# A change to a kernel

A Trainium2 kernel in Tile for eight cores. Each change is traced through the code before it is run; then its result is given, and at the end why.

## The inputs

From the reference program:

~~~python
kernel_name = 'mk_prb_d1_jaxref_r8_7519e2'
~~~

The reference program's inputs, by name, type and shape, before any split over the cores:

~~~text
L0_attn_x: bfloat16 [4, 1024, 128]
L0_attn_rby: bfloat16 [3]
L0_attn_Wq: bfloat16 [128, 128]
L0_attn_bq: bfloat16 [128]
L0_attn_Wk: bfloat16 [128, 128]
L0_attn_bk: bfloat16 [128]
L0_attn_Wv: bfloat16 [128, 128]
L0_attn_bv: bfloat16 [128]
L0_attn_Wo: bfloat16 [128, 128]
L0_attn_bo: bfloat16 [128]
L0_attn_ln_gamma: bfloat16 [128]
L0_attn_ln_beta: bfloat16 [128]
L0_ffn_gate_w: bfloat16 [128, 8]
L0_ffn_gate_b: bfloat16 [8]
L0_ffn_w1: bfloat16 [8, 128, 512]
L0_ffn_b1: bfloat16 [8, 512]
L0_ffn_w2: bfloat16 [8, 512, 128]
L0_ffn_b2: bfloat16 [8, 128]
~~~

## The kernel

This version passes the check below. Lines that stand in the diff are not repeated here, as marked.

~~~python
import math
from contextlib import ExitStack
import ml_dtypes
import numpy as np
import concourse.bass as bass
from concourse import mybir
from concourse.kernels.custom_comms.mesh import tile_mesh_allgather_device
F32 = mybir.dt.float32
BF16 = mybir.dt.bfloat16
I32 = mybir.dt.int32
U32 = mybir.dt.uint32
# ... lines 12 to 24 stand in the diff
    nc = tc.nc
    out = outs[0]
    v, s, g, pe_, sy = nc.vector, nc.scalar, nc.gpsimd, nc.tensor, nc.sync
    x = ins["L0_attn_x"]
    with ExitStack() as ctx:
        P1 = ctx.enter_context(tc.sbuf_pool(name="p1", bufs=1))
        WK = ctx.enter_context(tc.sbuf_pool(name="wk", bufs=2))
        PT = ctx.enter_context(tc.sbuf_pool(name="pt", bufs=4))
        HT = ctx.enter_context(tc.sbuf_pool(name="ht", bufs=3))
        SL = ctx.enter_context(tc.sbuf_pool(name="slow", bufs=1))
        psS = ctx.enter_context(tc.psum_pool(name="psS", bufs=2))
        psA = ctx.enter_context(tc.psum_pool(name="psA", bufs=1))
        psF = ctx.enter_context(tc.psum_pool(name="psF", bufs=3))
        def sb(shape, dt, name):
# ... lines 39 to 206 stand in the diff
            v.tensor_scalar(kb[:], kb[:], 1.0 / 1024.0, None, op0=ALU.mult)
            dk = sb([128, 1024], BF16, "dk")
            v.tensor_scalar(dk[:], KT[:], kb[:], None, op0=ALU.subtract)
            v.tensor_tensor(dk[:], dk[:], dk[:], op=ALU.mult)
            qq = sb([128, 512], BF16, "qq")
            v.tensor_tensor(qq[:], QT[:], QT[:], op=ALU.mult)
            qk = sb([128, 512], BF16, "qk")
            v.tensor_scalar(qk[:], QT[:], kb[:], None, op0=ALU.mult)
            mx = sb([128, 4], F32, "mx")
            yield
            for i, src in enumerate([dk[:, 0:512], dk[:, 512:1024], qq[:], qk[:]]):
                f = fbank()
                pe_.matmul(f[:], bd, src, start=True, stop=True)
                v.tensor_reduce(out=mx[:, i:i + 1], in_=f[:], op=ALU.max, axis=AX.X, apply_absolute_value=(i == 3))
                yield
            v.tensor_tensor(mx[:, 0:1], mx[:, 0:1], mx[:, 1:2], op=ALU.max)
            v.tensor_tensor(mx[:, 0:1], mx[:, 0:1], mx[:, 2:3], op=ALU.mult)
            v.tensor_scalar(mx[:, 0:1], mx[:, 0:1], SPREAD_LIMIT * SPREAD_LIMIT, None, op0=ALU.is_le)
            v.tensor_scalar(mx[:, 3:4], mx[:, 3:4], MEAN_LIMIT, None, op0=ALU.is_le)
            fl = sb([128, 1], BF16, "fl")
            v.tensor_tensor(fl[:], mx[:, 0:1], mx[:, 3:4], op=ALU.mult)
            f = fbank()
# ... lines 229 to 242 stand in the diff
            f = fbank()
            for j in range(4):
                pe_.matmul(f[:, j * 8:j * 8 + 8], xnTo[:, j * 128:(j + 1) * 128], gw[:], start=True, stop=True)
            v.tensor_tensor(lg[:], f[:, 0:32].rearrange("p (j e) -> p j e", e=8),
                            gbias[:].unsqueeze(1).to_broadcast([128, 4, 8]), op=ALU.add)
            for j in range(4):
                m8 = WK.tile([128, 8], F32, name="m8")
                i8 = WK.tile([128, 8], U32, name="i8")
                f8 = WK.tile([128, 2], F32, name="f8")
                mk = WK.tile([128, 8], F32, name="mk")
                v.max(m8[:], lg[:, j])
                v.max_index(i8[:], m8[:], lg[:, j])
                v.tensor_copy(f8[:], i8[:, 0:2])
                v.tensor_scalar(mk[:], io8[:], f8[:, 0:1], None, op0=ALU.is_equal)
                v.scalar_tensor_tensor(mask[:, j], io8[:], f8[:, 1:2], mk[:], op0=ALU.is_equal, op1=ALU.max)
            v.tensor_copy(mpad[:, :, 0:8], mask[:])
            yield
            f = fbank((128, 4, 128), BF16)
            for j in range(4):
                pe_.transpose(f[:, j], mpad[:, j], idb)
            v.tensor_copy(maskT[:].rearrange("p (j q) -> p j q", j=4), f[:])
            f = fbank()
            for j in range(4):
                pe_.matmul(f[:, j * 128:(j + 1) * 128], maskT[:, j * 128:(j + 1) * 128], b2[:], start=True, stop=True)
            v.tensor_tensor(acc[:], acc[:], f[:].rearrange("p (j d) -> p j d", j=4), op=ALU.add)
            yield
            b1f = sb([128, 8, 4], F32, "b1f")
            v.tensor_copy(b1f[:], b1[:])
            for e in range(8):
                h1 = HT.tile([128, 4, 512], BF16, name="h1")
                for c in range(4):
                    f = fbank()
                    pe_.matmul(f[:], w1[:, e].rearrange("p (q c) -> p q c", c=4)[:, :, c], xnTo[:], start=True, stop=True)
                    v.tensor_scalar(h1[:, c], f[:], b1f[:, e, c:c + 1], 0.0, op0=ALU.add, op1=ALU.max)
                    yield
                f = fbank()
                for j in range(4):
                    for c in range(4):
                        pe_.matmul(f[:, j * 128:(j + 1) * 128], h1[:, c, j * 128:(j + 1) * 128], w2[:, e, c],
                                   start=(c == 0), stop=(c == 3))
                    if j < 3:
                        yield
                for j in range(4):
# ... lines 286 to 336 stand in the diff
        rs2 = sb([128, 4], F32, "rs2")
        OT = sb([128, 4, 128], BF16, "OT")
        def project(ci):
            j0, nj = CHUNKS[ci]
            last = ci == len(CHUNKS) - 1
            ot = fbank((128, 4, 128), BF16)
            yp = fbank((128, 4, 128))
            for j in range(nj):
                pe_.matmul(yp[:, j], hbT[:, (j0 + j) * 128:(j0 + j + 1) * 128], idb, start=True, stop=False)
                pe_.transpose(ot[:, j], O[:, j0 + j], idb)
                v.tensor_scalar(OT[:, j0 + j], ot[:, j], cols[:, 2:3], sc[:, 3:4], op0=ALU.add, op1=ALU.mult)
                pe_.matmul(yp[:, j], OT[:, j0 + j], wT[:, 3], start=False, stop=True)
                st2 = WK.tile([128, 6], F32, name="st2")
                v.bn_stats(st2[:], yp[:, j])
                v.bn_aggr(mv2[:, j0 + j], st2[:])
            js = slice(j0, j0 + nj)
            if last:
                s.activation(rs2[:, js], mv2[:, js, 1], ACT.Sqrt, bias=sc[:, 4:5])
            for j in range(nj):
                v.scalar_tensor_tensor(U[:, j0 + j], yp[:, j], mv2[:, j0 + j, 0:1], gam[:], op0=ALU.subtract, op1=ALU.mult)
# ... lines 357 to 363 stand in the diff
            every = sb([128, 8, nj, 128], BF16, "every%d" % ci)
            for j in range(nj):
                v.scalar_tensor_tensor(mine[:, j], U[:, j0 + j], rs2[:, j0 + j:j0 + j + 1], acc[:, j0 + j],
                                       op0=ALU.mult, op1=ALU.add)
            tile_mesh_allgather_device(tc, every[:].rearrange("p r j d -> p r (j d)"), mine[:].rearrange("p j d -> p (j d)"),
                                       "R p f -> S p R f", replica_groups=[list(range(8))])
            sy.dma_start(out=ov[:, 0:4, j0:j0 + nj], in_=every[:, 0:4])
# ... lines 371 to 385 stand in the diff
                    v.tensor_scalar(m[:], m[:], -1.0, None, op0=ALU.mult)
                    for c in range(2):
                        s.activation(pr[:, c * 512:(c + 1) * 512], sps[c][:], ACT.Exp, bias=m[:])
                    prT = SL.tile([128, 8, 128], BF16, name="prT")
                    for c in range(2):
                        tp = fbank((128, 4, 128), BF16)
                        for k in range(4):
                            pe_.transpose(tp[:, k], pr[:, (4 * c + k) * 128:(4 * c + k + 1) * 128], idb)
# ... lines 394 to 403 stand in the diff
                pe_.transpose(tp[:, j], Os[:, j], idb)
            v.tensor_scalar(OsT[:], tp[:], sc[:, 3:4], None, op0=ALU.mult)
# ... lines 406 to 454 stand in the diff
~~~

## The check

Each version is built for the chip and then run in the instruction-level simulator with its race detector on. The run must end, and the outputs must be finite and agree with the reference within bounds. A version can fail by a data race, a semaphore race, a deadlock, NaN or inf, wrong values, a read of memory that it has not written, or a refusal by the build. The simulator fills memory that was never written with NaN and refuses most reads of bytes that still belong to an earlier tile. Tile gives a tile its slot at its first write; tiles of one tag take their slots in the order in which the code first writes them, while other ready work may be reordered; a deadlock over slots is found when the kernel is built. The race detector takes semaphore waits and drains, with what follows from them, as order. Queue order serves between TensorE's matmuls and transposes, except in the row-tile case below; on another engine it does not order a compute instruction's write after an earlier compute instruction's read, whatever the distance. It also counts as data races, when nothing orders them, two engines on one PSUM bank and 32-partition quadrant, reads included; two matmuls from different row tiles of one tiling mode into one bank and quadrant; and two Pool instructions in which different Q7 cores both read or both write the same 16 partitions, the cores being counted from each operand's start partition. A wait on an engine's compute instruction covers its earlier compute instructions. Most reads of SBUF or PSUM bytes last written under another tensor's name are refused, padding included.

## Change 1, to the kernel above

~~~diff
--- before.py
+++ after.py
@@ -12,13 +12,14 @@
 ALU = mybir.AluOpType
 ACT = mybir.ActivationFunctionType
 AX = mybir.AxisListType
+EG = mybir.EngineType
 SHIFT = 35.0
 MEAN_LIMIT = 30.0
 SPREAD_LIMIT = 85.0
 EPS = 1e-5
 MAGIC = 0x5F3759DF
 CHUNKS = [(0, 3), (3, 1)]
-GUARD_AT = 12
+GUARD_AT = 16
 def input_shard_spec():
     return {"L0_attn_x": (("core_a", "core_b"), None, None)}
 def kernel(tc, ins, outs):
@@ -39,168 +40,243 @@
             return P1.tile(shape, dt, name=name)
         def fbank(shape=(128, 512), dt=F32):
             return psF.tile(list(shape), dt, name="f", tag="f")
+        p_idx = np.arange(128)
+        cst = np.zeros((128, 10), dtype=np.float32)
+        cst[:, 0] = 10000.0 ** (-2.0 * (2 * (p_idx // 2)) / 128.0) / (2.0 * math.pi)
+        cst[:, 1] = 768.0 + 0.25 * (p_idx % 2)
+        for i in range(8):
+            cst[:, 2 + i] = ((p_idx // 8) % 8 == i)
+        mats = np.concatenate([np.eye(128), (p_idx[:, None] // 8 == p_idx[None, :] // 8)], axis=1).astype(ml_dtypes.bfloat16)
+        cst_d, mats_d = nc.inline_tensor(cst, name="cst"), nc.inline_tensor(mats, name="mats")
+        own = nc.partition_id() % 2
+        oth = 1 - own
         xt = sb([128, 2, 4, 128], BF16, "xt")
-        xv = x[0].rearrange("(h p j) d -> p h j d", h=2, p=128, j=4)
-        sy.dma_start(out=xt[:, 0], in_=xv[:, 0])
-        s.dma_start(out=xt[:, 1], in_=xv[:, 1])
+        xtf = xt[:].rearrange("p h j d -> p (h j d)")
         rby = sb([128, 3], BF16, "rby")
-        g.dma_start(out=rby[:], in_=ins["L0_attn_rby"][None, :].to_broadcast([128, 3]))
-        p_idx = np.arange(128)
-        cst = np.zeros((128, 18), dtype=np.float32)
-        cst[:, 0] = 10000.0 ** (-2.0 * (2 * (p_idx // 2)) / 128.0) / (2.0 * math.pi)
-        cst[:, 1] = 0.25 * (p_idx % 2)
-        for i in range(16):
-            cst[:, 2 + i] = (p_idx // 8 == i)
-        ct = sb([128, 18], F32, "ct")
-        sy.dma_start(out=ct[:], in_=nc.inline_tensor(cst, name="cst")[:, :])
-        mats = np.concatenate([np.eye(128), (p_idx[:, None] // 8 == p_idx[None, :] // 8)], axis=1).astype(ml_dtypes.bfloat16)
+        ct = sb([128, 10], F32, "ct")
         cm = sb([128, 2, 128], BF16, "cm")
-        sy.dma_start(out=cm[:].rearrange("p a b -> p (a b)"), in_=nc.inline_tensor(mats, name="mats")[:, :])
-        idb, bd = cm[:, 0], cm[:, 1]
         wall = sb([128, 4, 128], BF16, "wall")
-        for i, n in enumerate(["Wk", "Wq", "Wv", "Wo"]):
-            sy.dma_start(out=wall[:, i], in_=ins["L0_attn_" + n][:, :])
-        pos = sb([128, 1024], F32, "pos")
-        g.iota(pos[:].rearrange("p (h j q) -> p h j q", h=2, j=4), pattern=[[512, 2], [1, 4], [4, 128]], base=0,
-               channel_multiplier=0, allow_small_or_imprecise_dtypes=True)
-        rows = sb([128, 128], BF16, "rows")
-        g.memset(rows[:], 0.0)
-        for i, n in enumerate(["bq", "bk", "bv", "bo"]):
-            g.dma_start(out=rows[i:i + 1, :], in_=ins["L0_attn_" + n][None, :])
-        V = sb([128, 8, 16, 9], BF16, "V")
-        g.memset(V[:, :, :, 8:9], 1.0)
-        ones = sb([128, 128], BF16, "ones")
-        g.memset(ones[:], 1.0)
-        io8 = sb([128, 8], F32, "io8")
-        g.iota(io8[:], pattern=[[1, 8]], base=0, channel_multiplier=0, allow_small_or_imprecise_dtypes=True)
-        mpad = sb([128, 4, 128], BF16, "mpad")
-        g.memset(mpad[:], 0.0)
-        b2 = sb([128, 128], BF16, "b2")
-        g.memset(b2[:], 0.0)
+        colb = sb([128, 4], BF16, "colb")
         w1 = sb([128, 8, 512], BF16, "w1")
         w2 = sb([128, 8, 4, 128], BF16, "w2")
-        for q in range(4):
-            sy.dma_start(out=w1[:, 2 * q:2 * q + 2], in_=ins["L0_ffn_w1"][2 * q:2 * q + 2].rearrange("e h f -> h e f"))
-            sy.dma_start(out=w2[:, 2 * q:2 * q + 2], in_=ins["L0_ffn_w2"][2 * q:2 * q + 2].rearrange("e (p c) h -> p e c h", c=4))
         b1 = sb([128, 8, 4], BF16, "b1")
-        with nc.allow_non_contiguous_dma(reason="small bias"):
-            g.dma_start(out=b1[:], in_=ins["L0_ffn_b1"].rearrange("e (p c) -> p e c", c=4))
         gw = sb([128, 8], BF16, "gw")
-        g.dma_start(out=gw[:], in_=ins["L0_ffn_gate_w"][:, :])
         gbias = sb([128, 8], BF16, "gbias")
-        g.dma_start(out=gbias[:], in_=ins["L0_ffn_gate_b"][None, :].to_broadcast([128, 8]))
         gb = sb([128, 2, 128], BF16, "gb")
-        g.dma_start(out=gb[:, 0], in_=ins["L0_attn_ln_gamma"][None, :].to_broadcast([128, 128]))
-        g.dma_start(out=gb[:, 1], in_=ins["L0_attn_ln_beta"][None, :].to_broadcast([128, 128]))
-        g.dma_start(out=b2[0:8, :], in_=ins["L0_ffn_b2"][:, :])
-        own = nc.partition_id() % 2
+        b2 = sb([128, 128], BF16, "b2")
+        pos = sb([128, 512], F32, "pos")
+        V = sb([128, 8, 16, 9], BF16, "V")
+        ones = sb([128, 128], BF16, "ones")
+        io8 = sb([128, 8], F32, "io8")
+        mpad = sb([128, 4, 128], BF16, "mpad")
         sc = sb([128, 8], F32, "sc")
         warm = sb([128, 2], F32, "warm")
-        v.memset(warm[:], 0.0)
-        s.activation(warm[:, 0:1], warm[:, 1:2], ACT.Sin)
-        pm = 0.1 * math.sin(2.0 * math.pi * 0.25)
-        v.tensor_scalar(sc[:, 0:1], rby[:, 2:3], pm, 1.0, op0=ALU.mult, op1=ALU.add)
-        v.reciprocal(sc[:, 0:1], sc[:, 0:1])
-        v.tensor_tensor(sc[:, 0:1], sc[:, 0:1], ct[:, 0:1], op=ALU.mult)
-        u = sb([128, 1024], F32, "u")
-        kk = sb([128, 1024], F32, "kk")
+        u = sb([128, 2, 512], F32, "u")
+        ph = sb([128, 2, 512], I32, "ph")
+        offs = sb([128, 2], F32, "offs")
         peT = sb([128, 1024], BF16, "peT")
-        big = 1.5 * 2.0 ** 23
-        for h in range(2):
-            sl = slice(h * 512, h * 512 + 512)
-            s.activation(u[:, sl], pos[:, sl], ACT.Identity, scale=sc[:, 0:1], bias=ct[:, 1:2])
-            v.tensor_scalar(kk[:, sl], u[:, sl], big, big, op0=ALU.add, op1=ALU.subtract)
-            g.tensor_tensor(u[:, sl], u[:, sl], kk[:, sl], op=ALU.subtract)
-            s.activation(peT[:, sl], u[:, sl], ACT.Sin, scale=6.283185)
-        s.activation(warm[:, 0:1], warm[:, 1:2], ACT.Exp)
-        def rsqrt(dst, var, eps, n, tag):
-            a = WK.tile([128, n], F32, name=tag + "a", tag=tag + "a")
-            na = WK.tile([128, n], F32, name=tag + "n", tag=tag + "n")
-            y = WK.tile([128, n], F32, name=tag + "y", tag=tag + "y")
-            t = WK.tile([128, n], F32, name=tag + "t", tag=tag + "t")
-            v.tensor_scalar(a[:], var, eps, None, op0=ALU.add)
-            v.tensor_scalar(na[:], var, eps, -0.5, op0=ALU.add, op1=ALU.mult)
-            v.tensor_scalar(t[:].bitcast(I32), a[:].bitcast(I32), 1, None, op0=ALU.logical_shift_right)
-            v.tensor_scalar(y[:].bitcast(I32), t[:].bitcast(I32), -1.0, float(MAGIC), op0=ALU.mult, op1=ALU.add)
-            for it in range(2):
-                v.tensor_tensor(t[:], y[:], y[:], op=ALU.mult)
-                v.tensor_tensor(t[:], t[:], na[:], op=ALU.mult)
-                v.scalar_tensor_tensor(dst if it == 1 else y[:], t[:], 1.5, y[:], op0=ALU.add, op1=ALU.mult)
         xn = sb([128, 2, 4, 128], BF16, "xn")
         rstd = sb([128, 8], F32, "rstd")
         nmr = sb([128, 8], F32, "nmr")
         mv = sb([128, 8, 2], F32, "mv")
-        for h in range(2):
-            hs = slice(h * 4, h * 4 + 4)
-            for j in range(4):
-                st = WK.tile([128, 6], F32, name="st%d" % (h * 4 + j))
-                v.bn_stats(st[:], xt[:, h, j])
-                v.bn_aggr(mv[:, h * 4 + j], st[:])
-            rsqrt(rstd[:, hs], mv[:, hs, 1], EPS, 4, "r1%d" % h)
-            v.scalar_tensor_tensor(nmr[:, hs], mv[:, hs, 0], -1.0, rstd[:, hs], op0=ALU.mult, op1=ALU.mult)
-            for j in range(4):
-                i = h * 4 + j
-                if j == 3:
-                    s.activation(xn[:, h, j], xt[:, h, j], ACT.Identity, scale=rstd[:, i:i + 1], bias=nmr[:, i:i + 1])
-                else:
-                    v.tensor_scalar(xn[:, h, j], xt[:, h, j], mv[:, i, 0:1], rstd[:, i:i + 1], op0=ALU.subtract, op1=ALU.mult)
-        v.tensor_scalar(sc[:, 1:2], rby[:, 0:1], 0.1, 1.0, op0=ALU.mult, op1=ALU.add)
-        v.scalar_tensor_tensor(sc[:, 1:2], rby[:, 1:2], 0.05, sc[:, 1:2], op0=ALU.mult, op1=ALU.add)
-        v.scalar_tensor_tensor(sc[:, 1:2], rby[:, 2:3], 0.15, sc[:, 1:2], op0=ALU.mult, op1=ALU.add)
-        tension = abs(1.0 - 1.0)
-        assert tension == 0.0
-        v.tensor_scalar(sc[:, 1:2], sc[:, 1:2], 1.0 / math.sqrt(8.0), None, op0=ALU.mult)
-        hm = ct[:, 2:18]
         wT = sb([128, 4, 128], BF16, "wT")
         cols = sb([128, 4], F32, "cols")
         sbq = sb([128, 1], F32, "sbq")
         sm0 = sb([128, 1], F32, "sm0")
-        xnT = sb([128, 1024], BF16, "xnT")
         hT = sb([128, 1024], BF16, "hT")
         KT = sb([128, 1024], BF16, "KT")
         QT = sb([128, 512], BF16, "QT")
-        QM = sb([128, 16, 512], BF16, "QM")
+        QP = sb([128, 8, 512], BF16, "QP")
         xnTo = sb([128, 512], BF16, "xnTo")
         hbT = sb([128, 512], BF16, "hbT")
-        xo = sb([128, 4, 128], BF16, "xo")
         acc = sb([128, 4, 128], F32, "acc")
         mask = sb([128, 4, 8], F32, "mask")
         maskT = sb([128, 512], BF16, "maskT")
         flagi = sb([128, 1], I32, "flagi")
         O = sb([128, 4, 128], BF16, "O")
         gam = sb([128, 128], F32, "gam")
-        wps = fbank((128, 4, 128), BF16)
-        for i in range(4):
-            pe_.transpose(wps[:, i], wall[:, i], idb)
-        s.copy(wT[:], wps[:])
-        rps = fbank((128, 128), BF16)
-        pe_.transpose(rps[:], rows[:], idb)
-        v.tensor_copy(cols[:], rps[:, 0:4])
-        v.tensor_tensor(sbq[:], cols[:, 0:1], sc[:, 1:2], op=ALU.mult)
-        v.tensor_tensor(sm0[:], hm[:, 0:1], sc[:, 1:2], op=ALU.mult)
-        kp = psS.tile([128, 2, 512], F32, name="sg")
-        for h in range(2):
-            tp = fbank((128, 4, 128), BF16)
-            for j in range(4):
-                pe_.transpose(tp[:, j], xn[:, h, j], idb)
-            sl = slice(h * 512, h * 512 + 512)
-            v.tensor_tensor(hT[:, sl], tp[:].rearrange("p j q -> p (j q)"), peT[:, sl], op=ALU.add)
-            s.copy(xnT[:, sl], tp[:].rearrange("p j q -> p (j q)"))
-            pe_.matmul(kp[:, h], wT[:, 0], hT[:, sl], start=True, stop=True)
-            s.activation(KT[:, sl], kp[:, h], ACT.Identity, bias=cols[:, 1:2])
-        qp = psS.tile([128, 2, 512], F32, name="sg")
-        pe_.matmul(qp[:, 0], wT[:, 1], hT[:, bass.ds(own * 512, 512)], start=True, stop=True)
-        v.tensor_scalar(QM[:, 0], qp[:, 0], cols[:, 0:1], sm0[:], op0=ALU.add, op1=ALU.mult)
-        s.activation(QT[:], qp[:, 0], ACT.Identity, scale=sc[:, 1:2], bias=sbq[:])
-        for i in range(1, 16):
-            g.tensor_scalar(QM[:, i], QT[:], hm[:, i:i + 1], 1.0, op0=ALU.mult, op1=ALU.mult)
-        for h in range(2):
-            vp = fbank((128, 4, 128))
-            for j in range(4):
-                k = h * 4 + j
-                pe_.matmul(vp[:, j], hT[:, k * 128:(k + 1) * 128], wT[:, 2], start=True, stop=True)
-            v.tensor_copy(V[:, h * 4:h * 4 + 4, :, 0:8], vp[:].rearrange("p j (h d) -> p j h d", d=8))
-        v.tensor_copy(xnTo[:], xnT[:, bass.ds(own * 512, 512)])
+        idb, bd = cm[:, 0], cm[:, 1]
+        hm = ct[:, 2:10]
+        def rsqrt_ops(dst, var, eps, n, tag):
+            a = WK.tile([128, n], F32, name=tag + "a", tag=tag + "a")
+            na = WK.tile([128, n], F32, name=tag + "n", tag=tag + "n")
+            y = WK.tile([128, n], F32, name=tag + "y", tag=tag + "y")
+            t = WK.tile([128, n], F32, name=tag + "t", tag=tag + "t")
+            ops = [
+                lambda: v.tensor_scalar(a[:], var, eps, None, op0=ALU.add),
+                lambda: v.tensor_scalar(na[:], var, eps, -0.5, op0=ALU.add, op1=ALU.mult),
+                lambda: v.tensor_scalar(t[:].bitcast(I32), a[:].bitcast(I32), 1, None, op0=ALU.logical_shift_right),
+                lambda: v.tensor_scalar(y[:].bitcast(I32), t[:].bitcast(I32), -1.0, float(MAGIC), op0=ALU.mult, op1=ALU.add),
+            ]
+            for it in range(2):
+                ops += [
+                    lambda: v.tensor_tensor(t[:], y[:], y[:], op=ALU.mult),
+                    lambda: v.tensor_tensor(t[:], t[:], na[:], op=ALU.mult),
+                    lambda d=(dst if it == 1 else y[:]): v.scalar_tensor_tensor(d, t[:], 1.5, y[:], op0=ALU.add, op1=ALU.mult),
+                ]
+            return ops
+        with tc.manual_schedule(engines={EG.PE, EG.Activation, EG.DVE, EG.Pool}):
+            xv = x[0].rearrange("(h p j) d -> p h j d", h=2, p=128, j=4)
+            with nc.allow_non_contiguous_dma(reason="small bias"):
+                sy.dma_start(out=xt[:, 0], in_=xv[:, 0])
+                s.dma_start(out=xt[:, 1], in_=xv[:, 1])
+                sy.dma_start(out=rby[:], in_=ins["L0_attn_rby"][None, :].to_broadcast([128, 3]))
+                s.dma_start(out=ct[:], in_=cst_d[:, :])
+                sy.dma_start(out=cm[:].rearrange("p a b -> p (a b)"), in_=mats_d[:, :])
+                for i, n in ((1, "q"), (0, "k")):
+                    sy.dma_start(out=wall[:, i], in_=ins["L0_attn_W" + n][:, :])
+                    sy.dma_start(out=colb[:, 1 - i:2 - i], in_=ins["L0_attn_b" + n][:].unsqueeze(1))
+                for i, n in ((2, "v"), (3, "o")):
+                    sy.dma_start(out=wall[:, i], in_=ins["L0_attn_W" + n][:, :])
+                    sy.dma_start(out=colb[:, i:i + 1], in_=ins["L0_attn_b" + n][:].unsqueeze(1))
+                for q in range(4):
+                    sy.dma_start(out=w1[:, 2 * q:2 * q + 2], in_=ins["L0_ffn_w1"][2 * q:2 * q + 2].rearrange("e h f -> h e f"))
+                    sy.dma_start(out=w2[:, 2 * q:2 * q + 2],
+                                 in_=ins["L0_ffn_w2"][2 * q:2 * q + 2].rearrange("e (p c) h -> p e c h", c=4))
+                g.iota(pos[:].rearrange("p (j q) -> p j q", j=4), pattern=[[1, 4], [4, 128]], base=0,
+                       channel_multiplier=0, allow_small_or_imprecise_dtypes=True)
+                g.memset(V[:, :, :, 8:9], 1.0)
+                pm = 0.1 * math.sin(2.0 * math.pi * 0.25)
+                v.memset(warm[:], 0.0)
+                s.activation(warm[:, 0:1], warm[:, 1:2], ACT.Sin)
+                def stats(dyn, k):
+                    for j in range(4):
+                        st = WK.tile([128, 6], F32, name="st%d" % (k * 4 + j))
+                        yield lambda st=st, j=j: v.bn_stats(st[:], xtf[:, bass.ds(dyn * 512 + j * 128, 128)])
+                        yield lambda st=st, j=j: v.bn_aggr(mv[:, k * 4 + j], st[:])
+                so = list(stats(own, 0))
+                for i in (0, 2, 1, 4, 3, 6, 5, 7):
+                    so[i]()
+                v.tensor_scalar(sc[:, 0:1], rby[:, 2:3], pm, 1.0, op0=ALU.mult, op1=ALU.add)
+                rs_own = rsqrt_ops(rstd[:, 0:4], mv[:, 0:4, 1], EPS, 4, "r10")
+                rs_oth = rsqrt_ops(rstd[:, 4:8], mv[:, 4:8, 1], EPS, 4, "r11")
+                st_o = list(stats(oth, 1))
+                rs_own[0]()
+                v.reciprocal(sc[:, 0:1], sc[:, 0:1])
+                rs_own[1]()
+                rs_own[2]()
+                v.tensor_tensor(sc[:, 0:1], sc[:, 0:1], ct[:, 0:1], op=ALU.mult)
+                rs_own[3]()
+                st_o[0]()
+                v.scalar_tensor_tensor(offs[:, 1:2], sc[:, 0:1], 512.0, ct[:, 1:2], op0=ALU.mult, op1=ALU.add)
+                v.tensor_copy(offs[:, 0:1], ct[:, 1:2])
+                s.activation(u[:, 0], pos[:], ACT.Identity, scale=sc[:, 0:1], bias=offs[:, bass.ds(own, 1)])
+                s.activation(u[:, 1], pos[:], ACT.Identity, scale=sc[:, 0:1], bias=offs[:, bass.ds(oth, 1)])
+                rs_own[4]()
+                st_o[2]()
+                rs_own[5]()
+                st_o[1]()
+                rs_own[6]()
+                st_o[4]()
+                rs_own[7]()
+                st_o[3]()
+                st_o[6]()
+                rs_own[8]()
+                v.tensor_scalar(ph[:, 0], u[:, 0].bitcast(I32), 18, 18, op0=ALU.logical_shift_left, op1=ALU.logical_shift_right)
+                rs_own[9]()
+                st_o[5]()
+                st_o[7]()
+                for j in range(4):
+                    v.tensor_scalar(xn[:, 0, j], xtf[:, bass.ds(own * 512 + j * 128, 128)], mv[:, j, 0:1], rstd[:, j:j + 1],
+                                    op0=ALU.subtract, op1=ALU.mult)
+                v.tensor_scalar(ph[:, 1], u[:, 1].bitcast(I32), 18, 18, op0=ALU.logical_shift_left, op1=ALU.logical_shift_right)
+                wps = fbank((128, 2, 128), BF16)
+                for i in range(2):
+                    pe_.transpose(wps[:, 1 - i], wall[:, 1 - i], idb)
+                s.copy(wT[:, 0:2], wps[:])
+                s.activation(peT[:, 0:512], ph[:, 0], ACT.Sin, scale=-6.283185 / 16384.0, bias=3.1415925)
+                s.activation(peT[:, 512:1024], ph[:, 1], ACT.Sin, scale=-6.283185 / 16384.0, bias=3.1415925)
+                s.activation(warm[:, 0:1], peT[:, 1023:1024], ACT.Exp)
+                tpo = fbank((128, 4, 128), BF16)
+                for j in range(4):
+                    pe_.transpose(tpo[:, j], xn[:, 0, j], idb)
+                rs_oth[0]()
+                v.tensor_scalar(sc[:, 1:2], rby[:, 0:1], 0.1, 1.0, op0=ALU.mult, op1=ALU.add)
+                rs_oth[1]()
+                rs_oth[2]()
+                v.scalar_tensor_tensor(sc[:, 1:2], rby[:, 1:2], 0.05, sc[:, 1:2], op0=ALU.mult, op1=ALU.add)
+                rs_oth[3]()
+                v.tensor_tensor(hT[:, 0:512], tpo[:].rearrange("p j q -> p (j q)"), peT[:, 0:512], op=ALU.add)
+                qp = fbank()
+                pe_.matmul(qp[:], wT[:, 1], hT[:, 0:512], start=True, stop=True)
+                kp = psS.tile([128, 2, 512], F32, name="sg")
+                pe_.matmul(kp[:, 0], wT[:, 0], hT[:, 0:512], start=True, stop=True)
+                v.scalar_tensor_tensor(sc[:, 1:2], rby[:, 2:3], 0.15, sc[:, 1:2], op0=ALU.mult, op1=ALU.add)
+                rs_oth[4]()
+                v.tensor_scalar(sc[:, 1:2], sc[:, 1:2], 1.0 / math.sqrt(8.0), None, op0=ALU.mult)
+                rs_oth[5]()
+                v.tensor_copy(cols[:, 0:2], colb[:, 0:2])
+                rs_oth[6]()
+                v.tensor_tensor(sm0[:], hm[:, 0:1], sc[:, 1:2], op=ALU.mult)
+                rs_oth[7]()
+                v.tensor_tensor(sbq[:], cols[:, 0:1], sc[:, 1:2], op=ALU.mult)
+                rs_oth[8]()
+                v.tensor_scalar(QP[:, 0], qp[:], cols[:, 0:1], sm0[:], op0=ALU.add, op1=ALU.mult)
+                s.activation(KT[:, 0:512], kp[:, 0], ACT.Identity, bias=cols[:, 1:2])
+                rs_oth[9]()
+                s.activation(QT[:], qp[:], ACT.Identity, scale=sc[:, 1:2], bias=sbq[:])
+                v.scalar_tensor_tensor(nmr[:, 4:8], mv[:, 4:8, 0], -1.0, rstd[:, 4:8], op0=ALU.mult, op1=ALU.mult)
+                for j in range(4):
+                    g.tensor_scalar(xn[:, 1, j], xtf[:, bass.ds(oth * 512 + j * 128, 128)], rstd[:, 4 + j:5 + j], nmr[:, 4 + j:5 + j],
+                                    op0=ALU.mult, op1=ALU.add)
+                wps2 = fbank((128, 2, 128), BF16)
+                for i in range(2):
+                    pe_.transpose(wps2[:, i], wall[:, 2 + i], idb)
+                v.tensor_copy(wT[:, 2:4], wps2[:])
+                v.tensor_copy(xnTo[:], tpo[:].rearrange("p j q -> p (j q)"))
+        groups = []
+        for ci, (j0, nj) in enumerate(CHUNKS):
+            per = max(1, 4 // nj)
+            groups += [(ci, i, kb, per) for i in range(8) for kb in range(0, 8, per)]
+        NG = len(groups)
+        ps_of, pt_of = {}, {}
+        def scores(n):
+            ci, i, kb, per = groups[n]
+            j0, nj = CHUNKS[ci]
+            t = ps_of.get(n)
+            if t is None:
+                t = psS.tile([128, 2, 512], F32, name="sg")
+            for k in range(per):
+                for hi in range(2):
+                    r = slice(hi * 64, hi * 64 + 64)
+                    pe_.matmul(t[:, hi, k * nj * 128:(k + 1) * nj * 128], KT[r, (kb + k) * 128:(kb + k + 1) * 128],
+                               QP[r, i, j0 * 128:(j0 + nj) * 128], start=True, stop=True)
+            ps_of[n] = t
+        with tc.manual_schedule(engines={EG.PE, EG.Activation, EG.DVE, EG.Pool}):
+            with nc.allow_non_contiguous_dma(reason="small bias"):
+                scores(0)
+                tpx = fbank((128, 4, 128), BF16)
+                for j in range(4):
+                    pe_.transpose(tpx[:, j], xn[:, 1, j], idb)
+                v.tensor_tensor(hT[:, 512:1024], tpx[:].rearrange("p j q -> p (j q)"), peT[:, 512:1024], op=ALU.add)
+                vps = []
+                for h in range(2):
+                    vp = fbank((128, 4, 128))
+                    if h == 1:
+                        kp2 = fbank()
+                        pe_.matmul(kp2[:], wT[:, 0], hT[:, 512:1024], start=True, stop=True)
+                        v.tensor_scalar(KT[:, 512:1024], kp2[:], cols[:, 1:2], None, op0=ALU.add)
+                    for j in range(4):
+                        k = h * 4 + j
+                        pe_.matmul(vp[:, j], hT[:, k * 128:(k + 1) * 128], wT[:, 2], start=True, stop=True)
+                    v.tensor_copy(V[:, h * 4:h * 4 + 4, :, 0:8], vp[:].rearrange("p j (h d) -> p j h d", d=8))
+                    if h == 0:
+                        scores(1)
+                v.tensor_copy(cols[:, 2:4], colb[:, 2:4])
+                for i in range(1, 3):
+                    g.tensor_scalar(QP[:, i], QT[:], hm[:, i:i + 1], 1.0, op0=ALU.mult, op1=ALU.mult)
+                g.memset(ones[:], 1.0)
+                g.iota(io8[:], pattern=[[1, 8]], base=0, channel_multiplier=0, allow_small_or_imprecise_dtypes=True)
+                g.memset(mpad[:], 0.0)
+                g.memset(b2[:], 0.0)
+                g.dma_start(out=gw[:], in_=ins["L0_ffn_gate_w"][:, :])
+                g.dma_start(out=gbias[:], in_=ins["L0_ffn_gate_b"][None, :].to_broadcast([128, 8]))
+                g.dma_start(out=b1[:], in_=ins["L0_ffn_b1"].rearrange("e (p c) -> p e c", c=4))
+                g.dma_start(out=gb[:, 0], in_=ins["L0_attn_ln_gamma"][None, :].to_broadcast([128, 128]))
+                g.dma_start(out=gb[:, 1], in_=ins["L0_attn_ln_beta"][None, :].to_broadcast([128, 128]))
+                g.dma_start(out=b2[0:8, :], in_=ins["L0_ffn_b2"][:, :])
+                for i in range(3, 8):
+                    g.tensor_scalar(QP[:, i], QT[:], hm[:, i:i + 1], 1.0, op0=ALU.mult, op1=ALU.mult)
         def guard():
             kb = sb([128, 1], F32, "kb")
             v.tensor_reduce(out=kb[:], in_=KT[:], op=ALU.add, axis=AX.X)
@@ -229,14 +305,13 @@
             pe_.matmul(f[:, 0:1], ones[:], fl[:], start=True, stop=True)
             v.tensor_copy(flagi[:], f[:, 0:1])
             yield
-            v.tensor_scalar(hbT[:], hT[:, bass.ds(own * 512, 512)], cols[:, 3:4], None, op0=ALU.add)
-            v.tensor_copy(xo[:].rearrange("p j d -> p (j d)"), xt[:].rearrange("p h j d -> p (h j d)")[:, bass.ds(own * 512, 512)])
+            v.tensor_scalar(hbT[:], hT[:, 0:512], cols[:, 3:4], None, op0=ALU.add)
             v.tensor_scalar(sc[:, 3:4], rby[:, 2:3], 0.1 * math.sin(2.0 * math.pi * 0.5), 1.0, op0=ALU.mult, op1=ALU.add)
             v.tensor_scalar(sc[:, 4:5], rby[:, 1:2], 0.1 * EPS, EPS, op0=ALU.mult, op1=ALU.add)
             v.tensor_scalar(sc[:, 5:6], rby[:, 0:1], 0.1, 1.0, op0=ALU.mult, op1=ALU.add)
             v.scalar_tensor_tensor(sc[:, 5:6], rby[:, 2:3], 0.05, sc[:, 5:6], op0=ALU.mult, op1=ALU.add)
             v.tensor_scalar(gam[:], gb[:, 0], sc[:, 5:6], None, op0=ALU.mult)
-            v.tensor_tensor(acc[:], xo[:], gb[:, 1:2, :].to_broadcast([128, 4, 128]), op=ALU.add)
+            v.tensor_tensor(acc[:], xtf[:, bass.ds(own * 512, 512)].rearrange("p (j d) -> p j d", j=4), gb[:, 1:2, :].to_broadcast([128, 4, 128]), op=ALU.add)
             yield
         def ffn():
             lg = sb([128, 4, 8], F32, "lg")
@@ -286,51 +361,34 @@
                     v.scalar_tensor_tensor(acc[:, j], f[:, j * 128:(j + 1) * 128], mask[:, j, e:e + 1], acc[:, j],
                                            op0=ALU.mult, op1=ALU.add)
                 yield
-        groups = []
-        for ci, (j0, nj) in enumerate(CHUNKS):
-            per = max(1, 4 // nj)
-            blocks = [(ci, h, kb) for h in range(16) for kb in range(8)]
-            groups += [blocks[n:n + 2 * per] for n in range(0, 128, 2 * per)]
-        NG = len(groups)
-        ps_of, pt_of = {}, {}
-        def scores(n):
-            ci = groups[n][0][0]
-            j0, nj = CHUNKS[ci]
-            per = max(1, 4 // nj)
-            t = ps_of.get(n)
-            if t is None:
-                t = psS.tile([128, 2, 512], F32, name="sg")
-            for b, (_, h, kb) in enumerate(groups[n]):
-                c0 = (b % per) * nj * 128
-                pe_.matmul(t[:, b // per, c0:c0 + nj * 128], KT[:, kb * 128:(kb + 1) * 128],
-                           QM[:, h, j0 * 128:(j0 + nj) * 128], start=True, stop=True)
-            ps_of[n] = t
         def probs(n):
-            nj = CHUNKS[groups[n][0][0]][1]
-            w = max(1, 4 // nj) * nj * 128
+            w = groups[n][3] * CHUNKS[groups[n][0]][1] * 128
             pt = PT.tile([128, 2, 512], BF16, name="pt")
             s.activation(pt[:, :, 0:w], ps_of[n][:, :, 0:w], ACT.Exp, bias=-SHIFT)
             pt_of[n] = pt
         avs = [None]
-        rden = sb([128, 4, 4], F32, "rden")
+        rden = sb([128, 2, 2, 4], F32, "rden")
         def pv(n):
             pt = pt_of[n]
-            for b, (ci, h, kb) in enumerate(groups[n]):
-                j0, nj = CHUNKS[ci]
-                per = max(1, 4 // nj)
-                hh = h % 4
-                if kb == 0 and hh == 0:
-                    avs[0] = psA.tile([128, 4, 4, 9], F32, name="av")
-                av = avs[0]
-                for j in range(nj):
-                    c0 = (b % per) * nj * 128 + j * 128
-                    pe_.matmul(av[:, hh, j], pt[:, b // per, c0:c0 + 128], V[:, kb, h],
-                               start=(kb == 0 and hh == 0 and j == 0), stop=(kb == 7), skip_group_check=True)
-                if kb == 7 and hh == 3:
-                    v.reciprocal(rden[:, :, 0:nj], av[:, :, 0:nj, 8])
+            ci, i, kb, per = groups[n]
+            j0, nj = CHUNKS[ci]
+            if kb == 0 and i % 2 == 0:
+                avs[0] = psA.tile([128, 2, 2, 4, 9], F32, name="av")
+            av = avs[0]
+            for k in range(per):
+                for hi in range(2):
                     for j in range(nj):
-                        v.tensor_tensor(O[:, j0 + j, (h - 3) * 8:(h + 1) * 8].rearrange("p (g d) -> p g d", d=8),
-                                        av[:, :, j, 0:8], rden[:, :, j:j + 1].to_broadcast([128, 4, 8]), op=ALU.mult)
+                        c = k * nj * 128 + j * 128
+                        pe_.matmul(av[:, i % 2, hi, j], pt[:, hi, c:c + 128], V[:, kb + k, hi * 8 + i],
+                                   start=(kb + k == 0 and i % 2 == 0 and hi == 0 and j == 0), stop=(kb + k == 7),
+                                   skip_group_check=True)
+            if kb + per == 8 and i % 2 == 1:
+                v.reciprocal(rden[:, :, :, 0:nj], av[:, :, :, 0:nj, 8])
+                for hi in range(2):
+                    c = hi * 64 + (i - 1) * 8
+                    v.tensor_tensor(O[:, j0:j0 + nj, c:c + 16].rearrange("p j (g d) -> p g j d", d=8),
+                                    av[:, :, hi, 0:nj, 0:8], rden[:, :, hi, 0:nj].unsqueeze(3).to_broadcast([128, 2, nj, 8]),
+                                    op=ALU.mult)
         ov = out.rearrange("b s d -> (b s) d").rearrange("(r p j) d -> p r j d", r=8, p=128, j=4)
         U = sb([128, 4, 128], F32, "U")
         mv2 = sb([128, 4, 2], F32, "mv2")
@@ -357,7 +415,8 @@
             if last:
                 v.reciprocal(rs2[:, js], rs2[:, js])
             else:
-                rsqrt(rs2[:, js], mv2[:, js, 1], sc[:, 4:5], nj, "r2")
+                for op in rsqrt_ops(rs2[:, js], mv2[:, js, 1], sc[:, 4:5], nj, "r2"):
+                    op()
         def send(ci):
             j0, nj = CHUNKS[ci]
             mine = sb([128, nj, 128], BF16, "mine%d" % ci)
@@ -371,15 +430,22 @@
             s.dma_start(out=ov[:, 4:8, j0:j0 + nj], in_=every[:, 4:8])
         def slow_path():
             Os = SL.tile([128, 4, 128], BF16, name="Os")
-            for h in range(16):
-                for j in range(4):
+            Osf = Os[:].rearrange("p j d -> p (j d)")
+            QPf = QP[:].rearrange("p i q -> p (i q)")
+            Vf = V[:].rearrange("p k h d -> p k (h d)")
+            with tc.For_i(0, 32, 1) as ij:
+                i, j = ij // 4, ij % 4
+                qs = SL.tile([128, 128], BF16, name="qs")
+                v.tensor_copy(qs[:], QPf[:, bass.ds(ij * 128, 128)])
+                for hi in range(2):
+                    r = slice(hi * 64, hi * 64 + 64)
                     m2 = SL.tile([128, 2], F32, name="m2")
                     m = SL.tile([128, 1], F32, name="m")
                     pr = SL.tile([128, 1024], BF16, name="pr")
                     sps = []
                     for c in range(2):
                         sp = fbank()
-                        pe_.matmul(sp[:], QM[:, h, j * 128:(j + 1) * 128], KT[:, c * 512:(c + 1) * 512], start=True, stop=True)
+                        pe_.matmul(sp[:], qs[r, :], KT[r, c * 512:(c + 1) * 512], start=True, stop=True)
                         v.tensor_reduce(out=m2[:, c:c + 1], in_=sp[:], op=ALU.max, axis=AX.X)
                         sps.append(sp)
                     v.tensor_tensor(m[:], m2[:, 0:1], m2[:, 1:2], op=ALU.max)
@@ -394,10 +460,10 @@
                         v.tensor_copy(prT[:, 4 * c:4 * c + 4], tp[:])
                     op = fbank()
                     for k in range(8):
-                        pe_.matmul(op[:, 0:9], prT[:, k], V[:, k, h], start=(k == 0), stop=(k == 7))
+                        pe_.matmul(op[:, 0:9], prT[:, k], Vf[:, k, bass.ds(i * 9 + hi * 72, 9)], start=(k == 0), stop=(k == 7))
                     rr = SL.tile([128, 1], F32, name="rr")
                     v.reciprocal(rr[:], op[:, 8:9])
-                    v.tensor_scalar(Os[:, j, h * 8:h * 8 + 8], op[:, 0:8], rr[:], None, op0=ALU.mult)
+                    v.tensor_scalar(Osf[:, bass.ds(j * 128 + i * 8 + hi * 64, 8)], op[:, 0:8], rr[:], None, op0=ALU.mult)
             OsT = SL.tile([128, 4, 128], BF16, name="OsT")
             tp = fbank((128, 4, 128), BF16)
             for j in range(4):
@@ -406,49 +472,39 @@
             f = fbank()
             pe_.matmul(f[:], wT[:, 3], OsT[:].rearrange("p j q -> p (j q)"), start=True, stop=True)
             v.tensor_tensor(hbT[:], hbT[:], f[:], op=ALU.add)
-            v.memset(QM[:], 0.0)
-            for k in range(8):
-                v.memset(V[:, k, :, 0:8], 0.0)
+            v.memset(QP[:], 0.0)
+            v.memset(V[:, :, :, 0:8], 0.0)
             v.memset(O[:], 0.0)
         gd, bg = guard(), ffn()
-        first = CHUNKS[0]
-        n_first = sum(1 for gr in groups if gr[0][0] == 0)
-        scores(0)
-        scores(1)
-        for n in range(NG):
+        n_first = sum(1 for gr in groups if gr[0] == 0)
+        for n in range(0, NG, 2):
+            if n == GUARD_AT:
+                for _ in gd:
+                    pass
+                flag = nc.values_load(flagi[0:1, 0:1], min_val=0, max_val=128)
+                with tc.If(flag < 128):
+                    slow_path()
+                    scores(n)
+                    scores(n + 1)
             probs(n)
-            if n < GUARD_AT:
+            probs(n + 1)
+            with tc.manual_schedule(engines={EG.PE}):
                 if n + 2 < NG:
                     scores(n + 2)
+                    scores(n + 3)
                 pv(n)
-                next(gd, None)
-                if n >= 8:
+                pv(n + 1)
+                if n < GUARD_AT:
+                    next(gd, None)
+                    next(gd, None)
+                if n >= 4:
                     next(bg, None)
-            else:
-                if n == GUARD_AT:
-                    pv(n)
-                    for _ in gd:
-                        pass
-                    flag = nc.values_load(flagi[0:1, 0:1], min_val=0, max_val=128)
-                    with tc.If(flag < 128):
-                        slow_path()
-                        scores(n + 1)
-                        av = avs[0]
-                        for hh in range(4):
-                            for j in range(first[1]):
-                                pe_.matmul(av[:, hh, j], ones[:], V[:, 0, hh], start=(hh == 0 and j == 0), stop=False,
-                                           skip_group_check=True)
-                    scores(n + 2)
-                else:
-                    if n + 2 < NG:
-                        scores(n + 2)
-                    pv(n)
-                next(bg, None)
-                if n == n_first:
-                    project(0)
-                if n == NG - 5:
-                    for _ in bg:
-                        pass
-                    send(0)
+                    next(bg, None)
+            if n == n_first + 2:
+                project(0)
+            if n == NG - 6:
+                for _ in bg:
+                    pass
+                send(0)
         project(1)
         send(1)
~~~

### Trace

1. Hunks in order.
 - Constants: adds `EG`; `GUARD_AT` goes from 12 to 16.
 - Prologue: `cst` shrinks to 10 columns; `QM` [128,16,512] becomes `QP` [128,8,512]; `xnT`, `xo`, `rows` and `kk` go; the code is rewritten under `tc.manual_schedule`, with the own half first.
 - Groups: `scores` moves up and uses partition halves `r`.
 - `guard`: `hbT` comes from `hT[:, 0:512]`, `acc` straight from `xtf`.
 - `pv`/`rden`: `av` becomes [128,2,2,4,9].
 - `project`: `rsqrt_ops`, called in order.
 - Slow path: a `For_i` of 32 trips.
 - Main loop: steps of two, with two `next(gd)` and two `next(bg)` per trip.

2. Rotary phase: can the bit trick go wrong? `cst[:, 1]` is 768 or 768.25, and the angle adds at most about 1023/6.28 = 163 turns, so `u` stays in [512, 1024). There an fp32 mantissa step is 2^-14, and the low 14 bits are the fraction of a turn. A left shift by 18, then a logical right shift by 18, keeps exactly those. `ACT.Sin` of pi - 2*pi*f equals sin(2*pi*f). Own and other halves take their bias from `offs[:, bass.ds(own, 1)]` and `oth`, both columns written just before. Sound.

3. Prologue PSUM slots, tag "f", three slots: `wps`, `tpo`, `qp`, `wps2`, `tpx`, `vp`, `kp2`, `vp`. `wps2` needs `wps`, read by `s.copy(wT[:, 0:2], wps[:])`, issued earlier. `tpo` is last read by `v.tensor_copy(xnTo[:], ...)`, also earlier. The last reader of `qp` is the `QT` activation. By `kp2` and the second `vp`, `wps2` and `tpx` have been read too. No cycle. Banks: psS 2x2, psA 1, psF 3, that is 8.

4. Row tiles: `scores` puts partitions 0-63 and 64-127 in different row tiles. Do they share a bank? `t` is [128,2,512] fp32, so `t[:, hi]` is one 2 KiB bank and each row tile has its own. The Trainium skill's PSUM page forbids different row tiles in one bank at the same time; here the banks differ. On slot reuse the same `hi` meets the same bank, and `probs` reads in between. The first use of one slot, `kp`, is read by the `KT` activation before `scores(1)`.

5. Heads: `cst[:, 2+i]` is `(p//8) % 8 == i`, so rows of half `hi` hold head `hi*8+i`. `pv` takes `V[:, kb + k, hi * 8 + i]`, and O's columns `hi*64 + (i-1)*8` cover heads i-1 and i. The only `start` in an `av` tile is at kb 0, even i, hi 0, j 0; with the bank's bits cleared once, other columns overwrite and then accumulate. This matches the PSUM rule. Groups: 64 of `per` 1, then 16 of `per` 4, NG = 80; n = 16 is (0, 2, 0, 1), a fresh `av`, so the slow path need not repair one.

6. Slow path indices: `ij*128` is i*512 + j*128 in QPf; `i*9 + hi*72` is (hi*8+i)*9 in Vf; `j*128 + i*8 + hi*64` is the head's place in Osf. All inside their rows. Each bank reused by another `hi` is read by DVE or ACT first.

7. Does the interleaving of `guard` and `ffn` still keep the producer of `acc` ahead of its reader? `guard` yields: first after `mx = sb(...)` (yield 1); in the four-trip loop (yields 2 to 5); after `v.tensor_copy(flagi[:], f[:, 0:1])` (yield 6); after the `acc` write `v.tensor_tensor(acc[:], xtf[...], gb[:, 1:2, :]..., op=ALU.add)` (yield 7). So `acc` is first written in segment 7, the seventh `next`.
 `ffn` segment 1 is gating up to the yield after `v.tensor_copy(mpad[:, :, 0:8], mask[:])`. Segment 2 holds the transposes, the `b2` matmuls and `v.tensor_tensor(acc[:], acc[:], f[:].rearrange(...), op=ALU.add)`. The printed lines run on from `lg = sb(...)` with no earlier yield.

8. Main loop by hand.
 - n = 0: `next(gd)` twice, segments 1 and 2; `n >= 4` false.
 - n = 2: segments 3 and 4; still false.
 - n = 4: segments 5 and 6, the last ending at the yield after `flagi`. Now `n >= 4` holds, and `next(bg)` runs twice: segment 1, then segment 2, which reads `acc`.
 - n = 6: only now segment 7 writes `acc`.
 Before the change there was one `next(gd)` per n, so segment 7 came at n = 6, and `bg` began at n = 8. The new start of 4 moves the reader before the writer.

9. Does another line write `acc` earlier? `acc = sb([128, 4, 128], F32, "acc")` only declares it, and the other printed writers are the expert loop's `scalar_tensor_tensor`, in later `ffn` segments, and the guard's line. P1 has `bufs=1` and a name of its own for each tile, so nothing else supplies these bytes under that name. Can the scheduler put the guard's write first? Tile's dependencies follow the traced order; the later write overwrites bytes that the earlier add reads and writes, so it must come after. The manual schedule fixes only PE and does not help.

10. Consequence: at n = 4 DVE adds `b2` sums to an `acc` that was never written, NaN in the simulator. At n = 6 the guard overwrites `acc` in full with x plus beta, so the NaN need not reach the output; the `b2` term would then be lost. The unwritten read comes first.

11. Remaining places. `hbT` and `sc[:, 3:5]` are written in segment 7, and `project(0)` is at n = 66, far later. `GUARD_AT` 16, 66 and 74 are all even, so each branch is met. `ffn` may hold one "f" slot across yields while `project` takes two: three in all, which fits.

12. Forecast: one certain fault is found, the add into `acc` traced at n = 4 before its first write at n = 6. It is met on every schedule. It should first appear as a read of never-written memory; NaN on the way or a lost `b2` bias are the same fault seen later.

Verdict before the run: it reads memory that it has not written, or goes out of bounds (chance of passing: 4 in 100).

### Result

The version read memory that it had not written, or went out of bounds.

~~~text
concourse.bass_interp.WorkerFailure: Worker process crashed during simulation: 1 (exit code 1), 2 (exit code 1), 3 (exit code 1), 4 (exit code 1), 5 (exit code 1), 6 (exit code 1), 7 (exit code 1), 8 (exit code 1)
Worker 1 raised RuntimeError: Attempt to read data for sbuf tensor acc_163 (id: 44) accessed memory that's uninitialized
(The other workers' errors are in this exception's `raised`, and on stderr.)
~~~

## Trying a fix

Step 8 found this fault. The message's `acc_163` (id 44), reported by Worker 1, is the `acc` that the second `next(bg)` reads at n = 4. The gate must first open at n = 6, after `guard` has written it.

~~~diff
--- before.py
+++ after.py
@@ -498,5 +498,5 @@
                     next(gd, None)
                     next(gd, None)
-                if n >= 4:
+                if n >= 6:
                     next(bg, None)
                     next(bg, None)
~~~

At n = 6 the first `next(gd)` writes all of `acc` before either `next(bg)`. Ten `ffn` segments then precede the branch at n = 16, ending just after expert 0, with no open "f" tile. The 66 yielding segments end at n = 70, before `send(0)` at 74. At n = 66 the count is 62, so `project(0)` meets no open expert sum. The main risk is a race or wrong value that the early stop hid. Chance of passing: 83 in 100.

The patched version passed the check.

The run confirms that opening the gate one trip later removes the unwritten read; no chip run of the patched version is shown. The patch cures the fault; `ffn` now starts one trip later. "The gate must first open at n = 6" is too strong: n = 6 is the earliest start with these counts, but an earlier `acc` write would also serve.

## Why change 1 failed

The rule is the code's trace order, with the check's refusal of unwritten reads: in straight code, Tile on its own makes a read wait only for a write traced before it. Before the change the start at n = 8 lay behind the guard's last segment at n = 6. No chip run is shown; by the code the values would be wrong there too: the add reads leftover bytes, and the later full write erases the `b2` term.

The trace in hindsight. The forecast was right, and by the real cause. Steps 7 and 8 decided it, by counting the yields of both generators. The result settles the doubt of step 9 whether anything unseen writes `acc` earlier. Step 10's lost `b2` term follows from the code; the run stopped before showing it. Step 11's slot count can be read off the printed lines, since `project` takes only `ot` and `yp` from tag "f"; the patched version, which keeps those lines, ran through.

To carry over. When a change alters how often interleaved generators are advanced or when one starts, recount the yields by hand and check that the segment first writing a shared buffer is still traced before the other generator's first read.
